# Rebalancing the shared-FFN groups between the part before the routed expert slots and the part after them, with the Vector engine's program and the combine spacing

A Trainium2 kernel in raw Bass, reviewed for correctness before it was run.

## The reference

~~~python
import numpy as np
import jax
import jax.numpy as jnp
def _softmax(x, axis=-1):
    return jax.nn.softmax(x, axis=axis)
def _gelu(x):
    return jax.nn.gelu(x, approximate=True)
def _silu(x):
    return jax.nn.silu(x)
def _sigmoid(x):
    return jax.nn.sigmoid(x)
def _layernorm(x, axis=-1, eps=1e-05):
    m = jnp.mean(x, axis=axis, keepdims=True)
    v = jnp.var(x, axis=axis, keepdims=True)
    return (x - m) / jnp.sqrt(v + eps)
def _scatter_add(tgt, idx, src, axis=0):
    return tgt.at[idx].add(src)
def _segment_sum(src, seg, n):
    return jax.ops.segment_sum(src, seg, n)
kernel_name = 'mk_xattn_ffn_d1_seqx_r4_2b2fab'
def setup_inputs(seed: int=0):
    np.random.seed(seed)
    _w = jnp.asarray
    def _rec_inputs():
        import jax
        import jax.numpy as jnp
        _rk = jax.random.key(seed)
        x = -0.0002928 + 1 * jax.random.normal(jax.random.fold_in(_rk, 1), (16, 128, 256), jnp.float32)
        _lenS = 128 - jax.random.randint(jax.random.fold_in(_rk, 7), (16,), 0, max(1, 128 // 4) + 1, jnp.int32)
        _lenS2 = 128 - jax.random.randint(jax.random.fold_in(_rk, 8), (16,), 0, max(1, 128 // 4) + 1, jnp.int32)
        _ctx_1024P = jax.random.normal(jax.random.fold_in(_rk, 11), (16, 16, 256), jnp.float32)
        _ctx_1024c = jax.random.dirichlet(jax.random.fold_in(_rk, 511), 0.3 * jnp.ones((16,), jnp.float32), (16, 128))
        _ctx_1024t = jnp.einsum('bsk,bkd->bsd', _ctx_1024c, _ctx_1024P)
        _ctx_1024t = _ctx_1024t * jax.lax.rsqrt(jnp.mean(jnp.square(_ctx_1024t)) + 1e-12) * 0.953939
        ctx_1024 = -1.39393e-06 + 0.999914 * (_ctx_1024t + 0.3 * jax.random.normal(jax.random.fold_in(_rk, 611), (16, 128, 256), jnp.float32))
        _validS = jnp.arange(128)[None, :] < _lenS[:, None]
        _validS2 = jnp.arange(128)[None, :] < _lenS2[:, None]
        _causal = jnp.tril(jnp.ones((128, 128), dtype=bool))
        mask_Bx1x1xS2_ik0 = jnp.where(jnp.broadcast_to(_validS2[:, None, None, :], (16, 1, 1, 128)), 0, 1).astype(jnp.int32)
        mask_1x1xSxS2_ik0 = jnp.where(jnp.broadcast_to(_validS2[0:1, None, None, :], (1, 1, 128, 128)), 0, 1).astype(jnp.int32)
        return (x, ctx_1024, mask_Bx1x1xS2_ik0, mask_1x1xSxS2_ik0)
    x, ctx_1024, mask_Bx1x1xS2_ik0, mask_1x1xSxS2_ik0 = _rec_inputs()
    def _L0_xattn_setup():
        import jax, jax.numpy as jnp
        import numpy as np
        E, H = (256, 16)
        N, S, T = (2, 512, 512)
        key = jax.random.key(seed)
        ks = jax.random.split(key, 8)
        scale = 1.0 / np.sqrt(E)
        q = jax.random.normal(ks[0], (N, S, E), dtype=jnp.float32)
        k = jax.random.normal(ks[1], (N, T, E), dtype=jnp.float32)
        v = jax.random.normal(ks[2], (N, T, E), dtype=jnp.float32)
        pad_mask = jax.random.randint(ks[3], (N, 1, 1, T), 0, 2, dtype=jnp.int32)
        subsq_mask = jnp.tril(jnp.ones((S, T), dtype=jnp.int32))[None, None]
        Wq = jax.random.normal(ks[4], (E, E), dtype=jnp.float32) * scale
        Wk = jax.random.normal(ks[5], (E, E), dtype=jnp.float32) * scale
        Wv = jax.random.normal(ks[6], (E, E), dtype=jnp.float32) * scale
        bq = jnp.zeros((E,), dtype=jnp.float32)
        bk = jnp.zeros((E,), dtype=jnp.float32)
        bv = jnp.zeros((E,), dtype=jnp.float32)
        return {'query': q, 'key': k, 'value': v, 'pad_mask': pad_mask, 'subsq_mask': subsq_mask, 'Wq': Wq, 'bq': bq, 'Wk': Wk, 'bk': bk, 'Wv': Wv, 'bv': bv}
    _L0_xattn_all = _L0_xattn_setup()
    _L0_xattn_in = {k: v for k, v in _L0_xattn_all.items() if k in ('Wq', 'bq', 'Wk', 'bk', 'Wv', 'bv')}
    del _L0_xattn_all
    def _L0_ffn_setup():
        import jax, jax.numpy as jnp
        import numpy as np
        D = 256
        E = 12
        HS = 2 * D
        HR = 3 * D
        TAU = 1.5
        def _geglu(h):
            a, g = jnp.split(h, 2, axis=-1)
            return a * jax.nn.gelu(g, approximate=False)
        key = jax.random.key(seed)
        ks = jax.random.split(key, 12)
        def xavier(k, shape):
            fan_in, fan_out = (shape[-2], shape[-1])
            lim = jnp.sqrt(6.0 / (fan_in + fan_out))
            return jax.random.uniform(k, shape, jnp.float32, -lim, lim)
        x = jax.random.normal(ks[0], (2, 256, D), jnp.float32)
        Ws1 = xavier(ks[1], (D, 2 * HS))
        bs1 = jnp.zeros((2 * HS,), jnp.float32)
        Ws2 = xavier(ks[2], (HS, D))
        bs2 = jnp.zeros((D,), jnp.float32)
        We1 = xavier(ks[3], (E, D, 2 * HR))
        be1 = jnp.zeros((E, 2 * HR), jnp.float32)
        We2 = xavier(ks[4], (E, HR, D))
        be2 = jnp.zeros((E, D), jnp.float32)
        Wr = xavier(ks[5], (D, E))
        br = jnp.zeros((E,), jnp.float32)
        return {'x': x, 'Ws1': Ws1, 'bs1': bs1, 'Ws2': Ws2, 'bs2': bs2, 'We1': We1, 'be1': be1, 'We2': We2, 'be2': be2, 'Wr': Wr, 'br': br}
    _L0_ffn_all = _L0_ffn_setup()
    _L0_ffn_in = {k: v for k, v in _L0_ffn_all.items() if k in ('Ws1', 'bs1', 'Ws2', 'bs2', 'We1', 'be1', 'We2', 'be2', 'Wr', 'br')}
    del _L0_ffn_all
    return {'x': x, 'ctx_1024': ctx_1024, 'mask_Bx1x1xS2_ik0': mask_Bx1x1xS2_ik0, 'mask_1x1xSxS2_ik0': mask_1x1xSxS2_ik0, 'L0_xattn_Wq': _L0_xattn_in['Wq'], 'L0_xattn_bq': _L0_xattn_in['bq'], 'L0_xattn_Wk': _L0_xattn_in['Wk'], 'L0_xattn_bk': _L0_xattn_in['bk'], 'L0_xattn_Wv': _L0_xattn_in['Wv'], 'L0_xattn_bv': _L0_xattn_in['bv'], 'L0_ffn_Ws1': _L0_ffn_in['Ws1'], 'L0_ffn_bs1': _L0_ffn_in['bs1'], 'L0_ffn_Ws2': _L0_ffn_in['Ws2'], 'L0_ffn_bs2': _L0_ffn_in['bs2'], 'L0_ffn_We1': _L0_ffn_in['We1'], 'L0_ffn_be1': _L0_ffn_in['be1'], 'L0_ffn_We2': _L0_ffn_in['We2'], 'L0_ffn_be2': _L0_ffn_in['be2'], 'L0_ffn_Wr': _L0_ffn_in['Wr'], 'L0_ffn_br': _L0_ffn_in['br']}
def reference(x, ctx_1024, mask_Bx1x1xS2_ik0, mask_1x1xSxS2_ik0, L0_xattn_Wq, L0_xattn_bq, L0_xattn_Wk, L0_xattn_bk, L0_xattn_Wv, L0_xattn_bv, L0_ffn_Ws1, L0_ffn_bs1, L0_ffn_Ws2, L0_ffn_bs2, L0_ffn_We1, L0_ffn_be1, L0_ffn_We2, L0_ffn_be2, L0_ffn_Wr, L0_ffn_br):
    import jax
    import jax.numpy as jnp
    def _L0_xattn_ref(query, key, value, pad_mask, subsq_mask, Wq, bq, Wk, bk, Wv, bv):
        import jax, jax.numpy as jnp
        import numpy as np
        E, H = (256, 16)
        N, S, T = (2, 512, 512)
        n, s, e = query.shape
        t = value.shape[1]
        d = e // H
        q = (query @ Wq.T + bq).reshape(n, s, H, d).transpose(0, 2, 1, 3)
        k = (key @ Wk.T + bk).reshape(n, t, H, d).transpose(0, 2, 1, 3)
        v = (value @ Wv.T + bv).reshape(n, t, H, d).transpose(0, 2, 1, 3)
        att = jnp.einsum('bhsd,bhtd->bhst', q, k) / jnp.sqrt(jnp.float32(d))
        att = jnp.where(pad_mask == 0, jnp.float32(-1000000000.0), att)
        att = jnp.where(subsq_mask == 0, jnp.float32(-1000000000.0), att)
        prob = jax.nn.softmax(att, axis=-1)
        out = jnp.einsum('bhst,bhtd->bhsd', prob, v)
        return out.transpose(0, 2, 1, 3).reshape(n, s, e)
    def _L0_ffn_ref(x, Ws1, bs1, Ws2, bs2, We1, be1, We2, be2, Wr, br):
        import jax, jax.numpy as jnp
        import numpy as np
        D = 256
        E = 12
        HS = 2 * D
        HR = 3 * D
        TAU = 1.5
        def _geglu(h):
            a, g = jnp.split(h, 2, axis=-1)
            return a * jax.nn.gelu(g, approximate=False)
        B, T, Dm = x.shape
        xf = x.reshape(-1, Dm)
        ys = _geglu(xf @ Ws1 + bs1) @ Ws2 + bs2
        logits = (xf @ Wr + br) / TAU
        top_val, top_idx = jax.lax.top_k(logits, 2)
        top_w = jax.nn.softmax(top_val, axis=-1)
        onehot = jax.nn.one_hot(top_idx, E, dtype=x.dtype)
        w = jnp.einsum('nke,nk->ne', onehot, top_w)
        h = jnp.einsum('nd,edh->enh', xf, We1) + be1[:, None, :]
        act = _geglu(h)
        yE = jnp.einsum('enh,ehd->end', act, We2) + be2[:, None, :]
        yr = jnp.einsum('end,ne->nd', yE, w)
        return (ys + yr).reshape(B, T, Dm)
    x = x + _L0_xattn_ref(_layernorm(x, axis=-1), ctx_1024, ctx_1024, mask_Bx1x1xS2_ik0, mask_1x1xSxS2_ik0, L0_xattn_Wq, L0_xattn_bq, L0_xattn_Wk, L0_xattn_bk, L0_xattn_Wv, L0_xattn_bv)
    x = x + _L0_ffn_ref(_layernorm(x, axis=-1), L0_ffn_Ws1, L0_ffn_bs1, L0_ffn_Ws2, L0_ffn_bs2, L0_ffn_We1, L0_ffn_be1, L0_ffn_We2, L0_ffn_be2, L0_ffn_Wr, L0_ffn_br)
    return x
_drawn_inputs = setup_inputs
def setup_inputs(seed=0):
    import zlib
    import numpy as np
    out = dict(_drawn_inputs(seed))
    spreads = {'L0_xattn_bq': (0.0, 0.1),
     'L0_xattn_bk': (0.0, 0.1),
     'L0_xattn_bv': (0.0, 0.1),
     'L0_ffn_bs1': (0.0, 0.1),
     'L0_ffn_bs2': (0.0, 0.1),
     'L0_ffn_be1': (0.0, 0.1),
     'L0_ffn_be2': (0.0, 0.1),
     'L0_ffn_br': (0.0, 0.1)}
    factors = {}
    for name, (base, spread) in spreads.items():
        noise = np.random.default_rng([zlib.crc32(name.encode()), seed]).standard_normal(out[name].shape)
        drawn = base * np.exp(spread * noise) if base else spread * noise
        out[name] = jnp.asarray(drawn.astype(out[name].dtype))
    for name, factor in factors.items():
        out[name] = (out[name] * factor).astype(out[name].dtype)
    return out
~~~

## The kernel before

This version passed the check below.

Parts that the change does not touch are left out, as marked.

~~~python
import math
import concourse.bass as bass
from concourse import mybir
P = 128
B, S, D = 16, 128, 256
H, HD = 16, 16
N = B * S
PAIRS = B // 2
E = 12
HR, HS = 3 * D, 2 * D
KC = D // P
TAU = 1.5
EPS = 1e-5
FILL = -1e30
TILES = N // P
SLOTS = (2 * N + (P - 1) * E + (E - 2)) // P
RING = 3
W1R, W2R = KC * 2 * HR, (HR // P) * D
W1S, W2S = KC * 2 * HS, (HS // P) * D
SLOT_W = 2 * (W1R + W2R)
VW = 2 * HD
BIAS_W = 2 * HR + D
ROWS = E + 4
SHARED_ROW, V_ROW, K_ROW, Q_ROW = E, E + 1, E + 2, E + 3
C_ID = 0
C_EVEN = P
C_ODD = C_EVEN + 1
C_LOB = C_ODD + 1
C_ROW = C_LOB + 1
C_RANK = C_ROW + 1
C_PART = C_RANK + E
C_STEP = C_PART + 1
C_REGION = C_STEP + E - 1
C_ALL = C_REGION + E
C_UP = C_ALL
REGION = N
REGIONS = E + 1
def build(nc, x_d, ctx_d, pad_d, sub_d, wq_d, wk_d, wv_d, bias_d, bst_d, tab_d, ws1_d, ws2_d, w1_d,
# ... lines 39 to 41 left out
    ALU, ACT, AX = mybir.AluOpType, mybir.ActivationFunctionType, mybir.AxisListType
    vec, act, pool, pe_ = nc.vector, nc.scalar, nc.gpsimd, nc.tensor
    rows_in = nc.dram_tensor("rows_in", (REGIONS * REGION, D), f32, kind="Internal").ap()
    rows_out = nc.dram_tensor("rows_out", (SLOTS * P, D), f32, kind="Internal").ap()
# ... lines 46 to 177 left out
    pick2 = put("pick2", [P, TILES, E], f32, rt)
    chosen = put("chosen", [P, TILES, E], bf16, rt)
    before_b = put("before_b", [P, 2, E], bf16, rt)
    before_f = put("before_f", [P, E], f32, rt)
    assert rt[0] <= offset_of["xgh"]
    rt = [offset_of["up_bias"] + BIAS_W * 4]
    eq = put("eq", [P, TILES, E], f32, rt)
    cnt_i = put("cnt_i", [P, E], i32, rt)
    cnt_s = put("cnt_s", [P, E], i32, rt)
    tiles_e = put("tiles_e", [P, E], f32, rt)
    cum_e = put("cum_e", [P, E], f32, rt)
    assert rt[0] <= offset_of["mask_b"]
    rt = [offset_of["mask_b"]]
    past = put("past", [P, 3, E - 1], f32, rt)
    assert rt[0] <= offset_of["up_bias"] + 2 * BIAS_W * 4
    ga = [ring_at + SLOT_W * 4]
    gath = put("gath", [P, TILES, 2, D], f32, ga)
    ident = const[:, C_ID:C_ID + P]
    ps_s = nc.alloc_psum_tensor("ps_s", [P, 4, 512], f32)
    ps_t = nc.alloc_psum_tensor("ps_t", [P, 2, 512], f32)
    ps_o = nc.alloc_psum_tensor("ps_o", [P, 512], f32)
    ps_x = nc.alloc_psum_tensor("ps_x", [P, 512], f32)
    step_bank = [ps_x[:, :], ps_t[:, 1, :]]
    sum_bank = [ps_t[:, 0, 0:D], ps_o[:, 0:D]]
    hid_bank = [ps_t[:, 0, 0:D], ps_t[:, 1, 0:D], ps_s[:, 3, 0:D]]
    def sem(name):
        return nc.alloc_semaphore(name)
    ident_in, const_in, x_in, x_next_in, x_third_in, x_rest_in, ctx_in, ctx_next_in, wq_in, wk_in, wv_in = map(sem, (
        "ident_in", "const_in", "x_in", "x_next_in", "x_third_in", "x_rest_in", "ctx_in", "ctx_next_in",
        "wq_in", "wk_in", "wv_in"))
    bias_in, mask_in, pad_rest_in, zero_out, shared_in = map(sem, (
        "bias_in", "mask_in", "pad_rest_in", "zero_out", "shared_in"))
    masks_ready, wk_hi, wq_hi, wv_hi, wk_lo, wq_lo, wv_lo = map(sem, (
        "masks_ready", "wk_hi", "wq_hi", "wv_hi", "wk_lo", "wq_lo", "wv_lo"))
    bias_cut_done, bias_ready, cut_ready, c_hi, c_split = map(sem, (
        "bias_cut_done", "bias_ready", "cut_ready", "c_hi", "c_split"))
    scores_ready, shifted, maxed, exp_done, pt_ready, pt_copied, pv_done, normed = map(sem, (
        "scores_ready", "shifted", "maxed", "exp_done", "pt_ready", "pt_copied", "pv_done", "normed"))
    ot_copied, ot_ready = sem("ot_copied"), sem("ot_ready")
    added, idents_ready, setup_ready = sem("added"), sem("idents_ready"), sem("setup_ready")
    router_in, upper_in = sem("router_in"), sem("upper_in")
    v_ones = sem("v_ones")
    xb_ready, xb_hi, xb_free, ln1_var, ln1_rs, ln2_var, ln2_rs, xn1_ready, xn2_ready, xn2_saved = map(sem, (
        "xb_ready", "xb_hi", "xb_free", "ln1_var", "ln1_rs", "ln2_var", "ln2_rs", "xn1_ready",
        "xn2_ready", "xn2_saved"))
    vstep, nstep, ln1_bn, pstep, pstep2, pconv = map(sem, (
        "vstep", "nstep", "ln1_bn", "pstep", "pstep2", "pconv"))
    zero_ready = sem("zero_ready")
    chosen_ready, ranks_ready, tables_ready, rows_ready, scattered, ex_ready, gap_ready = map(sem, (
        "chosen_ready", "ranks_ready", "tables_ready", "rows_ready", "scattered", "ex_ready", "gap_ready"))
    out_rows_ready = sem("out_rows_ready")
    slots_ready, rows_spread = sem("slots_ready"), sem("rows_spread")
    weights_ready, wstep = sem("weights_ready"), sem("wstep")
    xt_ready, xt_hi, xt_lo = map(sem, ("xt_ready", "xt_hi", "xt_lo"))
    xrow_in = [sem("xrow_in0"), sem("xrow_in1")]
    y_out = [sem("y_out0"), sem("y_out1")]
    up_ready = [sem(f"up_ready{i}") for i in range(3)]
    up_copied = [sem(f"up_copied{i}") for i in range(3)]
    first_bias_in, up_bias_in = sem("first_bias_in"), sem("up_bias_in")
    gelu_done = [sem(f"gelu_done{i}") for i in range(3)]
    hid_done = [sem(f"hid_done{i}") for i in range(3)]
    ht_ready = [sem(f"ht_ready{i}") for i in range(3)]
    ht_hi = [sem(f"ht_hi{i}") for i in range(3)]
    ht_lo = [sem(f"ht_lo{i}") for i in range(3)]
    y_ready, y_done, shared_bias_in = map(sem, (
        "y_ready", "y_done", "shared_bias_in"))
    y_half = sem("y_half")
    xg_ready, xg_hi, xg_lo, chunk_up, gated, hidden, hidden_hi, hidden_lo, down_done, sums_ready, sums_done = map(sem, (
        "xg_ready", "xg_hi", "xg_lo", "chunk_up", "gated", "hidden", "hidden_hi", "hidden_lo",
        "down_done", "sums_ready", "sums_done"))
    raw1_in, raw2_in, conv_hi, converted = map(sem, ("raw1_in", "raw2_in", "conv_hi", "converted"))
    gathered = [sem(f"gathered{t}") for t in range(TILES)]
    combined, stored = sem("combined"), sem("stored")
    HI = ["k", "q", "xT"]
    FIRST = ["xT", "k", "q", "v"]
    HI_FIRST = [s for s in FIRST if s in HI]
    first_bank = [ps_s[:, 0, :], ps_x[:, :], ps_s[:, 1, :], ps_t[:, 1, :]]
    def keys_of(km, a):
        return km[:, a, :, :, :].rearrange("p r b t -> p (r b t)")
    MASK_A, MASK_B = 2, 8
    BATCHES = ((0, 8), (8, 12), (12, 16))
    BATCH_OF = {PAIRS - 2: 0, PAIRS - 1: 1}
    def batch_in(p):
        return BATCH_OF.get(p) if isinstance(p, int) else None
    def order(p, first, last):
        if last:
            return ["r", "l", "n"]
        if first:
            return ["xT", "k", "q", "v", "xT"]
        if isinstance(p, int) and p == 1:
            return ["k", "q", "v", "xT"]
        if isinstance(p, int) and p == PAIRS - 2:
            return ["r", "k", "q", "v", "l", "n", "R", "L"]
        return ["r", "k", "q", "v", "l", "xT"]
    def base_of(p, first):
        if first:
            return len(FIRST)
        if isinstance(p, int) and p in (1, PAIRS - 1):
            return len(FIRST) + 5 if p == 1 else base_of(PAIRS - 2, False) + 8
        return 6 * p + len(FIRST) - 3
    def index_of(s, p, first, last, again=False):
        todo = order(p, first, last)
        return base_of(p, first) + (todo.index(s, todo.index(s) + 1) if again else todo.index(s))
    def bank_of(s, p, first, last, again=False):
        return index_of(s, p if isinstance(p, int) else 0, first, last, again) % 2
    def hi_index(s, p, first, again=False):
        if first:
            return len(HI_FIRST) + (["xT", "k", "q", "xT"].index(s, 1 if again else 0))
        return len(HI_FIRST) + 4 + (p - 1) * 3 + HI.index(s)
    def each_pair(eng, body):
        body(0, 0, True, False)
        body(1, 1, False, False)
        with eng.Fori(0, (PAIRS - 4) // 2) as i:
            body(i * 2 + 2, 0, False, False)
            body(i * 2 + 3, 1, False, False)
        body(PAIRS - 2, 0, False, False)
        body(PAIRS - 1, 1, False, True)
    UNITS = 4 * PAIRS
    PIECES = HR // D
    CHUNKS = HS // P
    FRONT_G = 3
    GROUPS = TILES // 2
    FRONT = 2 * FRONT_G
    BACK_PLACE = E % RING
    BACK_CHUNKS = CHUNKS * (GROUPS - FRONT_G)
    def chunk(g, c):
        return CHUNKS * g + c
    def chunk_buf(g, c):
        return chunk(g - FRONT_G if g >= FRONT_G else g, c) % 3
    FILLS, FILL_ROWS = REGIONS, REGION // P
    FILLS_FIRST = FILLS - 2 * (PAIRS - 4)
    OUT_ROWS = E // (PAIRS - 4)
    LAST_R = base_of(PAIRS - 1, False)
    PAIR_STEPS_END = base_of(PAIRS - 1, False) + len(order(PAIRS - 1, False, True))
    block = nc.Block()
    with block:
        @block.sync
        def _(sp):
            def load_ctx(pp):
                sp.dma_start(c_raw[:, :, :], ctx_d[:, bass.ds(pp * 256, 256)].rearrange("(c p) n -> p c n", p=P))\
                    .then_inc(ctx_in, 16)
            load_ctx(0)
            sp.dma_start(x_all[:, 0:2 * D].rearrange("p (t d) -> p t d", d=D),
                         x_d[0:2 * P, :].rearrange("(t p) d -> p t d", p=P)).then_inc(x_in, 16)
            sp.dma_start(wq_raw[:, :, :], wq_d.rearrange("(c p) n -> p c n", p=P)).then_inc(wq_in, 16)
            sp.dma_start(const[:, P:], const_d[:, P:C_ALL]).then_inc(const_in, 16)
            sp.dma_start(sub_b[:, :], sub_d).then_inc(mask_in, 16)
            sp.dma_start(pad_b[:, 0:MASK_A * S], pad_d[0:MASK_A * S].partition_broadcast(P)).then_inc(mask_in, 16)
            sp.dma_start(wv_raw[:, :, :], wv_d.rearrange("(c p) n -> p c n", p=P)).then_inc(wv_in, 16)
            sp.dma_start(bias_raw[:, :], tab_d).then_inc(bias_in, 16)
            sp.dma_start(x_all[:, 2 * D:4 * D].rearrange("p (t d) -> p t d", d=D),
                         x_d[2 * P:4 * P, :].rearrange("(t p) d -> p t d", p=P)).then_inc(x_next_in, 16)
            sp.dma_start(ctx_next[:, :, :], ctx_d[:, 256:512].rearrange("(c p) n -> p c n", p=P)).then_inc(ctx_next_in, 16)
            sp.dma_start(x_all[:, 4 * D:6 * D].rearrange("p (t d) -> p t d", d=D),
                         x_d[4 * P:6 * P, :].rearrange("(t p) d -> p t d", p=P)).then_inc(x_third_in, 16)
            sp.dma_start(pad_b[:, MASK_A * S:], pad_d[MASK_A * S:].partition_broadcast(P)).then_inc(pad_rest_in, 16)
            sp.dma_start(x_all[:, 6 * D:].rearrange("p (t d) -> p t d", d=D),
                         x_d[6 * P:, :].rearrange("(t p) d -> p t d", p=P)).then_inc(x_rest_in, 16)
            sp.dma_start(upper[:, :], const_d[:, C_UP:]).then_inc(upper_in, 16)
            sp.dma_start(wr[:, :, :], wr_d.rearrange("(c p) n -> p c n", p=P)).then_inc(router_in, 16)
            sp.dma_start(br[:, :], br_d.partition_broadcast(P)).then_inc(router_in, 16)
            sp.wait_ge(c_split, 1)
            load_ctx(2)
            sp.wait_ge(wk_lo, 1)
            sp.wait_ge(wq_lo, 1)
            sp.wait_ge(wv_lo, 1)
            sp.dma_start(stage1[:, 0:W1S].rearrange("p (c n) -> p c n", c=KC),
                         ws1_d.rearrange("(c p) n -> p c n", p=P)).then_inc(shared_in, 16)
            sp.dma_start(stage2[:, 0:W2S].rearrange("p (c n) -> p c n", n=D),
                         ws2_d.rearrange("(c p) n -> p c n", p=P)).then_inc(shared_in, 16)
            sp.dma_start(bst[:, :], bst_d).then_inc(shared_bias_in, 16)
            def fill(c):
                sp.dma_start(rows_in[bass.ds(c * FILL_ROWS * P, FILL_ROWS * P), :]
                             .rearrange("(p r) d -> p (r d)", p=P).rearrange("p (r n) -> p r n", n=2 * D),
                             y_row[:, :, :].rearrange("p (o t) d -> p o (t d)", o=1).broadcast_to([P, FILL_ROWS // 2, 2 * D]))\
                    .then_inc(zero_out, 16)
            def fill_out(c):
                sp.dma_start(rows_out[bass.ds(c * OUT_ROWS * P + (SLOTS - E) * P, OUT_ROWS * P), :]
                             .rearrange("(p r) d -> p (r d)", p=P).rearrange("p (r n) -> p r n", n=D),
                             y_row[:, 0:1, :].broadcast_to([P, OUT_ROWS, D])).then_inc(zero_out, 16)
            sp.wait_ge(zero_ready, 1)
            fill(0)
            def save_xn2(q):
                sp.wait_ge(xn2_ready, q + 1)
                sp.dma_start(xn2_all[:, bass.ds(q * 2 * D, 2 * D)], xn2p[:, :, :].rearrange("p t d -> p (t d)")).then_inc(xn2_saved, 16)
            def pair(p, first):
                if first:
                    sp.wait_ge(c_split, 3)
                    load_ctx(3)
                    for c in range(1, FILLS_FIRST):
                        fill(c)
                else:
                    save_xn2(p - 1)
                    sp.wait_ge(c_split, p + 3)
                    load_ctx(p + 3)
                    for k in range(2):
                        fill(p * 2 + (FILLS_FIRST - 2 + k))
                    fill_out(p - 1)
            pair(0, True)
            with sp.Fori(1, PAIRS - 3) as p:
                pair(p, False)
            save_xn2(PAIRS - 4)
            for q in range(PAIRS - 3, PAIRS):
                save_xn2(q)
            def row_of(s):
                return sp.value_load(tab_row[0:1, bass.ds(s, 1)], min_val=0, max_val=(REGIONS * REGION // P - 1) * P)
            def load_slot(s, par):
                row = row_of(s)
                if not (isinstance(s, int) and s < 2):
                    sp.wait_ge(xt_ready, s - 1)
                sp.dma_start(xrow[:, par, :], rows_in[bass.ds(row, P), :]).then_inc(xrow_in[par], 16)
            def store_y(s, par):
                sp.wait_ge(y_done, s + 1)
                sp.dma_start(rows_out[bass.ds(s * P, P), :], y_row[:, par, :]).then_inc(y_out[par], 16)
            sp.wait_ge(xn2_saved, 16 * PAIRS)
            sp.wait_ge(scattered, 16 * 2 * TILES)
            sp.dma_start(xrow[:, 0, :], rows_in[0:P, :]).then_inc(xrow_in[0], 16)
            sp.wait_ge(tables_ready, 1)
            for s in range(1, 3):
                load_slot(s, s % 2)
            assert (SLOTS - 3) % 2 == 0
            with sp.Fori(0, (SLOTS - 3) // 2) as i:
                for k in range(2):
                    load_slot(i * 2 + (3 + k), (3 + k) % 2)
                    store_y(i * 2 + k, k)
            for i in range(3):
                store_y(SLOTS - 3 + i, (SLOTS - 3 + i) % 2)
            for t in range(TILES):
                sp.wait_ge(combined, 2 * (t + 1))
                sp.dma_start(out_d[t * P:(t + 1) * P, :], x_all[:, t * D:(t + 1) * D]).then_inc(stored, 16)
            sp.wait_ge(stored, 16 * TILES)
        @block.tensor
        def _(pe):
            def transposes(dst, src, n):
                for c in range(KC):
                    for b in range(n):
                        last = pe_.transpose(dst[:, (c * n + b) * P:(c * n + b + 1) * P],
                                             src[:, b, c * P:(c + 1) * P], ident)
                return last
            def step(s, pp, par, idx, bank, first=False, parts=(0, 1)):
                if not first and 0 in parts:
# ... lines 419 to 515 left out
            SPIN = 1
# ... lines 517 to 733 left out
            SH, RANKS_IN = RING - 1, 1
            TURN = 10
# ... lines 736 to 824 left out
        def _(sc):
# ... lines 826 to 1020 left out
            ATURN = 6
# ... lines 1022 to 1046 left out
        def _(ve):
# ... lines 1048 to 1236 left out
            def rank_step(idx, bank, batch):
                ve.wait_ge(xb_ready, idx + 1)
                ve.wait_ge(xb_free, idx)
                positions(step_bank[bank], batch).then_inc(xb_free, 1)
            def x_group_lo(g):
                ve.wait_ge(xg_hi, g + 1)
                vec.tensor_tensor(xgl[:, :, :], ps_x[:, :].rearrange("p (c n) -> p c n", c=KC),
                                  xgh[:, :, :].bitcast(f32), ALU.subtract).then_inc(xg_lo, 1)
            def last_pair(p):
# ... lines 1246 to 1248 left out
                residual(p - 1, 1)
                x_group_lo(0)
                softmax_shift(p * 4 + 2, 2, p * 2 + 1)
                softmax_shift(p * 4 + 3, 3, p * 2 + 1)
# ... lines 1253 to 1314 left out
            LAST = len(BATCHES) - 1
# ... lines 1316 to 1349 left out
                chain(vec.tensor_tensor(past[:, 2, :], past[:, 0, :], tiles_e[:, 0:E - 1], ALU.mult))
                chain(vec.tensor_reduce(slot_col[:, :], past[:, :, :], AX.X, ALU.add))
                chain(vec.scalar_tensor_tensor(slot_f[:, :], slot_col[:, 2:3], -1.0, part, ALU.mult, ALU.add))
                vec.scalar_tensor_tensor(slot_col[:, 2:3], slot_col[:, 0:1], float(REGION // P), slot_f[:, :],
                                         ALU.mult, ALU.add).then_inc(slots_ready, 1)
                chain(vec.tensor_tensor(base_e[:, :], cum_e[:, :], tiles_e[:, :], ALU.subtract))
                chain(vec.scalar_tensor_tensor(base_e[:, :], base_e[:, :], float(P), const[:, C_REGION:C_REGION + E],
                                               ALU.mult, ALU.subtract))
            def slot_tables():
                ve.wait_ge(rows_spread, 1)
                expert, place, row = (ps_t[:, 1, j * SLOTS:(j + 1) * SLOTS] for j in range(3))
                vec.tensor_scalar(tab_out[:, :], tab_half[:, :], 16.0, None, ALU.mult)
                vec.tensor_scalar(tab_row[:, :], row, float(P), None, ALU.mult)
                vec.tensor_copy(tab_ring[:, :], place)
                vec.tensor_scalar(tab_need[:, :], expert, 2.0, None, ALU.add).then_inc(tables_ready, 1)
            def chunk_gate(g, c):
                b = chunk_buf(g, c)
                ve.wait_ge(gated, chunk(g, c) + 1)
                if g == FRONT_G and c < PIECES:
                    ve.wait_ge(ht_ready[b], SLOTS)
                elif chunk(g, c) >= 3:
                    ve.wait_ge(hidden_lo, chunk(g, c) - 2)
                vec.scalar_tensor_tensor(ag[b][:, 0, :], ps_s[:, c, 0:D], bst[:, c:c + 1], ag[b][:, 1, :],
                                         ALU.add, ALU.mult).then_inc(hidden, 1)
            def hidden_low(g, c):
                b = chunk_buf(g, c)
                ve.wait_ge(hidden_hi, chunk(g, c) + 1)
                vec.tensor_tensor(hTl[b][:, :, :], ag[b][:, 0, :].rearrange("p (t n) -> p t n", t=2),
                                  hTh[b][:, :, :].bitcast(f32), ALU.subtract).then_inc(hidden_lo, 1)
            def sums(g):
                ve.wait_ge(sums_ready, g + 1)
                for t in range(2):
                    a = x_all[:, (2 * g + t) * D:(2 * g + t + 1) * D]
                    last = vec.tensor_tensor(a, sum_bank[t], a, ALU.add)
                last.then_inc(sums_done, 1)
            def add_bias(s, i, place):
                cols = slice(i * 2 * D, (i + 1) * 2 * D)
                bias = up_bias[:, bass.ds(place, 1), cols].rearrange("p o n -> p (o n)")
                ve.wait_ge(up_ready[i], s + 1)
                if not (isinstance(s, int) and s == 0):
                    ve.wait_ge(ht_ready[i], s)
                vec.tensor_tensor(ag[i][:, :, :].rearrange("p a n -> p (a n)"), ps_s[:, i, :], bias, ALU.add)\
                    .then_inc(up_copied[i], 1)
            def gate(s, i):
                ve.wait_ge(gelu_done[i], s + 1)
                vec.tensor_tensor(ag[i][:, 0, :], ag[i][:, 0, :], ps_s[:, i, D:2 * D], ALU.mult).then_inc(hid_done[i], 1)
            def hid_lo(s, i):
                ve.wait_ge(ht_hi[i], s + 1)
                vec.tensor_tensor(hTl[i][:, :, :], hid_bank[i].rearrange("p (c n) -> p c n", c=2),
                                  hTh[i][:, :, :].bitcast(f32), ALU.subtract).then_inc(ht_lo[i], 1)
            def x_lo(s):
                ve.wait_ge(xt_hi, s + 1)
                vec.tensor_tensor(xTl[:, :, :], ps_x[:, 0:D].rearrange("p (c n) -> p c n", c=KC),
                                  xTh[:, :, :].bitcast(f32), ALU.subtract).then_inc(xt_lo, 1)
            def y_low(s, place):
                bias = up_bias[:, bass.ds(place, 1), 2 * HR:BIAS_W].rearrange("p o n -> p (o n)")
                ve.wait_ge(y_ready, s + 1)
                vec.tensor_tensor(y_lo[:, :], ps_o[:, D:2 * D], bias, ALU.add).then_inc(y_half, 1)
            def y_copy(s, par, turn):
                if not (isinstance(turn, int) and turn == 0):
                    ve.wait_ge(y_out[par], 16 * turn)
                ve.wait_ge(y_half, s + 1)
                vec.tensor_tensor(y_row[:, par, :], ps_o[:, 0:D], y_lo[:, :], ALU.add).then_inc(y_done, 1)
            def ring_place(s):
                return ve.value_load(tab_ring[0:1, bass.ds(s, 1)], min_val=0, max_val=RING - 1)
            def tile(s, par, turn, prev, place, last=False):
                hid_lo(s - 1, 0)
                add_bias(s, 0, place)
                hid_lo(s - 1, 1)
                gate(s, 0)
                add_bias(s, 1, place)
                hid_lo(s - 1, 2)
                gate(s, 1)
                add_bias(s, 2, place)
                if last:
                    x_group_lo(FRONT_G)
                else:
                    x_lo(s + 1)
                gate(s, 2)
                following = None if last else ring_place(s + 1)
                y_low(s - 1, prev)
                y_copy(s - 1, par, turn)
                return following
            ln2_apply(PAIRS - 2)
            norm(PAIRS - 1, 0)
            residual(PAIRS - 1, 0)
            choose(0, 1)
            choose(1, 1)
            ve.wait_ge(shared_bias_in, 16)
            norm(PAIRS - 1, 1)
            residual(PAIRS - 1, 1)
            router("l", PAIRS - 2, LAST_R + 1, 1)
            chunk_gate(0, 0)
            chunk_gate(0, 1)
            rank_step(LAST_R + 2, 1, 1)
            hidden_low(0, 0)
            hidden_low(0, 1)
            chunk_gate(0, 2)
            chunk_gate(0, 3)
            ln2_apply(PAIRS - 1)
            ve.wait_ge(xb_free, LAST_R + 3)
            row_numbers(1)
            x_group_lo(1)
            hidden_low(0, 2)
            router("l", PAIRS - 1, PAIR_STEPS_END + 1, 1)
            ve.wait_ge(xb_free, PAIR_STEPS_END + 2)
            choose(0, LAST)
            hidden_low(0, 3)
            choose(1, LAST)
            chunk_gate(1, 0)
            chunk_gate(1, 1)
            last_positions()
            row_numbers(LAST)
            hidden_low(1, 0)
            sums(0)
            hidden_low(1, 1)
            chunk_gate(1, 2)
            hidden_low(1, 2)
            tile_counts()
            slot_columns()
            x_group_lo(2)
            chunk_gate(1, 3)
            hidden_low(1, 3)
            chunk_gate(2, 0)
            sums(1)
            hidden_low(2, 0)
            slot_tables()
            chunk_gate(2, 1)
            hidden_low(2, 1)
            chunk_gate(2, 2)
            hidden_low(2, 2)
            chunk_gate(2, 3)
            hidden_low(2, 3)
            x_lo(0)
            out_places()
            out_rows()
            ve.wait_ge(first_bias_in, 16)
            add_bias(0, 0, 0)
            sums(FRONT_G - 1)
            gate(0, 0)
            add_bias(0, 1, 0)
            gate(0, 1)
            add_bias(0, 2, 0)
            x_lo(1)
            gate(0, 2)
            ve.wait_ge(tables_ready, 1)
            def tiles(first, last, prev, place):
                for s in range(first, last):
                    following = tile(s, (s - 1) % 2, (s - 1) // 2, prev, place, s == SLOTS - 1)
                    prev, place = place, following
                return prev, place
            VTURN = 12
            ahead = (SLOTS - 3) % VTURN + 1
            assert ahead % 2
            prev, place = tiles(1, 3, ring_place(0), ring_place(1))
            tiles(3, ahead, prev, place)
            with ve.Fori(0, (SLOTS - 3) // VTURN) as i:
                prev, place = ring_place(i * VTURN + (ahead - 1)), ring_place(i * VTURN + ahead)
                for k in range(VTURN):
                    following = tile(i * VTURN + (ahead + k), k % 2, i * (VTURN // 2) + (ahead - 1 + k) // 2, prev, place)
                    prev, place = place, following
            tiles(SLOTS - 2, SLOTS, ring_place(SLOTS - 3), ring_place(SLOTS - 2))
            def combine(t):
                ve.wait_ge(gathered[t], 32)
                if t == 0:
                    ve.wait_ge(weights_ready, 1)
                ve.wait_ge(sums_done, t // 2 + 1)
                a = x_all[:, t * D:(t + 1) * D]
                for k in range(2):
                    vec.scalar_tensor_tensor(a, gath[:, t, k, :], w_top[:, k, t:t + 1], a, ALU.mult, ALU.add)\
                        .then_inc(combined, 1)
                    ve.wait_ge(combined, 2 * t + k + 1)
            def after_chunk(t):
                return (5 * t) // 4 + 4
            BETWEEN = [t for t in range(TILES - 2) if after_chunk(t) < CHUNKS * (GROUPS - FRONT_G)]
            def combine_behind(g, c):
                for t in BETWEEN:
                    if after_chunk(t) == CHUNKS * (g - FRONT_G) + c:
                        combine(t)
            hid_lo(SLOTS - 1, 0)
            hid_lo(SLOTS - 1, 1)
            hid_lo(SLOTS - 1, 2)
            chunk_gate(FRONT_G, 0)
            chunk_gate(FRONT_G, 1)
            y_low(SLOTS - 1, ring_place(SLOTS - 1))
            y_copy(SLOTS - 1, (SLOTS - 1) % 2, (SLOTS - 1) // 2)
            chunk_gate(FRONT_G, 2)
            for g in range(FRONT_G, GROUPS):
                if g == FRONT_G:
                    for c in range(PIECES):
                        hidden_low(g, c)
                else:
                    chunk_gate(g, 0)
                    hidden_low(g, 0)
                    chunk_gate(g, 1)
                    sums(g - 1)
                    hidden_low(g, 1)
                    combine_behind(g, 0)
                    chunk_gate(g, 2)
                    hidden_low(g, 2)
                    combine_behind(g, 1)
                if g + 1 < GROUPS:
                    x_group_lo(g + 1)
                if g > FRONT_G:
                    combine_behind(g, 2)
                chunk_gate(g, 3)
                hidden_low(g, 3)
                combine_behind(g, 3)
            sums(GROUPS - 1)
            for t in range(len(BETWEEN), TILES):
                combine(t)
        @block.gpsimd
        def _(gp):
            def rstd(var_sem, out_sem, mv, ve_t, rs_t, q, step_sem):
                gp.wait_ge(var_sem, q + 1)
                pool.tensor_tensor(ve_t[:, :], mv[:, :, 1], eps[:, :], ALU.add).then_inc(step_sem, 1)
                gp.wait_ge(step_sem, q + 1)
                pool.tensor_tensor(rs_t[:, :], ve_t[:, :], half[:, :], ALU.pow).then_inc(out_sem, 1)
            def convert(src, hi_ap, lo_ap, count, between=None):
                n = src.shape[1]
                for c in range(0, n, PIECE):
                    last = pool.tensor_scalar(hi_ap[:, c:c + PIECE], src[:, c:c + PIECE], 1.0, 0.0, ALU.mult, ALU.add)
                last.then_inc(conv_hi, 1)
                gp.wait_ge(conv_hi, count)
                for c in range(0, n, PIECE):
                    if between and c == PIECE:
                        between()
                    last = pool.tensor_tensor(lo_ap[:, c:c + PIECE], src[:, c:c + PIECE],
                                              hi_ap[:, c:c + PIECE].bitcast(f32), ALU.subtract)
                return last
            def convert_down(src, both_ap, count):
                both = both_ap.rearrange("p (c h n) -> p c h n", h=2, n=D)
                raw = src.rearrange("p (c n) -> p c n", n=D)
                for c in range(0, raw.shape[1], 2):
                    last = pool.tensor_scalar(both[:, c:c + 2, 0, :], raw[:, c:c + 2, :], 1.0, 0.0, ALU.mult, ALU.add)
                last.then_inc(conv_hi, 1)
                gp.wait_ge(conv_hi, count)
                for c in range(0, raw.shape[1], 2):
                    last = pool.tensor_tensor(both[:, c:c + 2, 1, :], raw[:, c:c + 2, :],
                                              both[:, c:c + 2, 0, :].bitcast(f32), ALU.subtract)
                return last
            SH, PIECE = RING - 1, 512
            def split_ctx(q):
                raw = ctx_next if q == 1 else c_raw
                if q == 1:
                    gp.wait_ge(ctx_next_in, 16)
                else:
                    gp.wait_ge(ctx_in, 16 * max(q, 1))
                if q >= 2:
                    gp.wait_ge(xb_free, index_of("v", q - 3, q == 3, False) + 1 if q > 2 else FIRST.index("v") + 1)
                hi, lo = cTh[q % 2], cTl[q % 2]
                pool.tensor_scalar(hi[:, :, :], raw[:, :, :], 1.0, 0.0, ALU.mult, ALU.add).then_inc(c_hi, 1)
                gp.wait_ge(c_hi, q + 1)
                pool.tensor_tensor(lo[:, :, :], raw[:, :, :], hi[:, :, :].bitcast(f32), ALU.subtract).then_inc(c_split, 1)
            def normalise_x(q):
                rstd(ln1_var, ln1_rs, mv1, ve1, rs1, q, pstep)
                gp.wait_ge(ln1_rs, q + 1)
                if q:
                    gp.wait_ge(xb_ready, first_step("xT", q - 1) + 1)
                for b in range(2):
                    last = pool.tensor_scalar(xn1[:, b, :], x_all[:, (2 * q + b) * D:(2 * q + b + 1) * D], mv1[:, b, 0:1],
                                              rs1[:, b:b + 1], ALU.subtract, ALU.mult)
                last.then_inc(xn1_ready, 1)
            def first_step(s, q):
                if q == 0:
                    return FIRST.index(s)
                if s == "xT":
                    return index_of(s, max(q - 2, 0), q <= 2, False, q == 2)
                return index_of(s, q - 1, q == 1, False)
            split_ctx(0)
            gp.wait_ge(setup_ready, 1)
            rstd(ln1_var, ln1_rs, mv1, ve1, rs1, 0, pstep)
            gp.wait_ge(xn1_ready, 1)
            gp.wait_ge(wv_hi, 1)
            pool.tensor_tensor(wvl[:, :, :], wv_raw[:, :, :], wvh[:, :, :].bitcast(f32), ALU.subtract).then_inc(wv_lo, 1)
            normalise_x(1)
            split_ctx(1)
            shared_w1 = stage1[:, 0:W1S]
            def shared_up_hi():
                gp.wait_ge(shared_in, 32)
                for c in range(0, W1S, PIECE):
                    last = pool.tensor_scalar(ring[:, SH, c:c + PIECE], shared_w1[:, c:c + PIECE], 1.0, 0.0, ALU.mult, ALU.add)
                last.then_inc(conv_hi, 1)
            def shared_up_lo(c0, c1):
                gp.wait_ge(conv_hi, 1)
                for c in range(c0, c1, PIECE):
                    pool.tensor_tensor(ring[:, SH, W1S + c:W1S + c + PIECE], shared_w1[:, c:c + PIECE],
                                       ring[:, SH, c:c + PIECE].bitcast(f32), ALU.subtract)
            def shared_down():
                convert_down(stage2[:, 0:W2S], ring[:, SH, 2 * W1S:2 * W1S + 2 * W2S], 2).then_inc(converted, 1)
            def load_raw1(e):
                gp.dma_start(stage1[:, :].rearrange("p (c n) -> p c n", c=KC),
                             w1_d[e, :, :].rearrange("(c p) n -> p c n", p=P)).then_inc(raw1_in, 16)
            def load_raw2(e):
# ... lines 1644 to 1797 left out
def kernel(**inputs):
# ... lines 1799 to 1841 left out
    args = [nc.dram_tensor(f"in_{n}", a.shape, mybir.dt.from_np(a.dtype), kind="ExternalInput").ap()
            for n, a in arrays.items()]
    out = nc.dram_tensor("out_0", (N, D), mybir.dt.float32, kind="ExternalOutput").ap()
# ... lines 1845 to 1848 left out
~~~

## The change

The shared FFN runs over eight groups of two token tiles. Some groups run before the 43 routed slots, while routing is computed, and the rest run afterwards beside the weighted combine. This version puts two groups in front instead of three, so the expert slots can start sooner. The Vector program loses its third front group, and the combines are spread over the longer back part, at three back chunks for every two tiles.

~~~diff
--- before.py
+++ after.py
@@ -294,9 +294,9 @@
         body(PAIRS - 1, 1, False, True)
     UNITS = 4 * PAIRS
     PIECES = HR // D
     CHUNKS = HS // P
-    FRONT_G = 3
+    FRONT_G = 2
     GROUPS = TILES // 2
     FRONT = 2 * FRONT_G
     BACK_PLACE = E % RING
     BACK_CHUNKS = CHUNKS * (GROUPS - FRONT_G)
@@ -1466,21 +1466,11 @@
             chunk_gate(1, 2)
             hidden_low(1, 2)
             tile_counts()
             slot_columns()
-            x_group_lo(2)
             chunk_gate(1, 3)
             hidden_low(1, 3)
-            chunk_gate(2, 0)
-            sums(1)
-            hidden_low(2, 0)
             slot_tables()
-            chunk_gate(2, 1)
-            hidden_low(2, 1)
-            chunk_gate(2, 2)
-            hidden_low(2, 2)
-            chunk_gate(2, 3)
-            hidden_low(2, 3)
             x_lo(0)
             out_places()
             out_rows()
             ve.wait_ge(first_bias_in, 16)
@@ -1519,9 +1509,9 @@
                     vec.scalar_tensor_tensor(a, gath[:, t, k, :], w_top[:, k, t:t + 1], a, ALU.mult, ALU.add)\
                         .then_inc(combined, 1)
                     ve.wait_ge(combined, 2 * t + k + 1)
             def after_chunk(t):
-                return (5 * t) // 4 + 4
+                return (3 * t) // 2 + 4
             BETWEEN = [t for t in range(TILES - 2) if after_chunk(t) < CHUNKS * (GROUPS - FRONT_G)]
             def combine_behind(g, c):
                 for t in BETWEEN:
                     if after_chunk(t) == CHUNKS * (g - FRONT_G) + c:
~~~

## The check

The check is the build for the chip, then a run in the instruction-level simulator with its race detector on. The run must end, and the outputs must be finite and agree with the reference within bounds. The ways it can end:

A. it passes
B. a data race: two accesses to the same memory (SBUF, PSUM or DRAM) that nothing orders, a PSUM bank conflict among them
C. a semaphore race: a wait that different increments can meet, or an increment or clear that is not ordered with a wait and can change what the wait sees
D. deadlock or hang: instructions wait on each other for ever, whether the build finds the cycle, the simulator stops, or the run times out
E. NaN or inf turns up in an output or on the way
F. wrong values: finite, but they differ from the reference by more than the check allows
G. a read of memory that was never written or still holds another tile's data, or an access out of bounds
H. the build refuses the kernel: no space, an operand or instruction that the hardware rules do not allow, or a check of the builder such as low-precision accumulation
I. the chip stops the program with an error

## The review, before the run

Constants: `TILES`=16, `GROUPS`=8, `CHUNKS`=4, `PIECES`=3, `SLOTS`=43. With `FRONT_G = 2`, front chunks are 0..7, back chunks are 8..31, and `BACK_CHUNKS` is 24.

**Counts on Vector.**
- `chunk_gate` runs 0..7, then 8, 9, 10 after the slots, then 11..31. Each chunk occurs once, in order, so `gated`, `hidden` and `hidden_lo` keep absolute meaning.
- `hidden_low` also runs 0..31, once each.
- `x_group_lo`: 0 in `last_pair`, 1 in front, 2 through `x_group_lo(FRONT_G)` in the last tile, then 3..7 through `x_group_lo(g + 1)`.
- `sums`: the literal `sums(1)` is gone, but `sums(FRONT_G - 1)` after `add_bias(0, 0, 0)` is now group 1. The back loop gives 2..6, and the tail gives 7. Nothing is missing or doubled.

**Three-buffer rotation.** Eight front chunks are not a multiple of three, so a plain `chunk(g, c) % 3` would start the back at buffer 2. `chunk_buf` restarts at `g - FRONT_G`, so chunks 8, 9, 10 use buffers 0, 1, 2. This matches `ht_ready[b] >= SLOTS` for `c < PIECES`. Chunk 11 uses buffer 0 and waits `hidden_lo >= 9`, which covers chunk 8. The three-chunk distance holds afterwards.

**Front to slot handover.** The last front chunks 5, 6, 7 leave buffers 2, 0, 1. `add_bias(0, i, 0)` overwrites `ag[i]` without an `ht_ready` wait. Vector has already passed `hidden_low(1, 3)`, which waits `hidden_hi >= 8`, so ScalarE's reads are over.

**PSUM.** `sum_bank[0]` and `hid_bank[0]` are the same bank. `sums(1)` still precedes `gate(0, 0)`, so it reads before the first hidden transpose that `hid_done[0]` can release. `slot_tables` reads `ps_t[:, 1, :]`, which is also `hid_bank[1]`, and it precedes `gate(0, 1)`. Under the Trainium skill's PSUM page, different engines in one bank and quadrant must be kept apart; these gates do that.

**Routing tables.** `slot_columns` raises `slots_ready` before `chunk_gate(1, 3)`. `slot_tables` waits `rows_spread` only after `hidden_low(1, 3)`. A TensorE spread anywhere after the ups of chunk (1, 2) and before the ups of slot 0 can be satisfied. A spread before (1, 2) or after slot 0's ups would close a cycle. The removed calls carry no `chain` increments, so Vector's step counting is unchanged.

**Combine.** `after_chunk(t) = (3*t)//2 + 4` gives 4, 5, 7, 8, 10, 11, 13, 14, 16, 17, 19, 20, 22, 23. All 14 values are below 24, and every one falls on a `combine_behind` call.
- `sums(g - 1)` runs before `combine_behind(g, 0)`. The tight cases are t=10 at index 19 (g=6, needs sums 5) and t=12 at index 22 (g=7, needs sums 6). Both are already done.
- Tiles 14 and 15 follow `sums(7)`.
- Tiles stay ascending, so `combined >= 2*(t+1)` in the store loop names the right tile.
- The first combine comes after `y_copy(SLOTS - 1)`, so waiting for gathers does not hold back the final slot store.

**Memory and numerics.** The `put` calls shown and the PSUM allocations precede `FRONT_G`, so their layout does not move. `gath` sits from ring place 1, and `BACK_PLACE` is 0; neither changes. Per-token arithmetic is the same.

**Least trust.** The TensorE, ScalarE and much of the GpSimd programs are not shown and do not change. A literal group 2 in their front would process it twice or miscount `xg_ready` and `sums_ready`, most likely a hang. A spread tied to a literal group-2 chunk would do the same. Against this, `chunk_buf`'s front/back split is redundant at `FRONT_G = 3`, since 12 is divisible by 3. `FRONT` and `BACK_CHUNKS` are also derived from `FRONT_G`. Both suggest the other engines are written for a variable front.

Chances: A 0.63, B 0.08, C 0.03, D 0.19, E 0.01, F 0.03, G 0.01, H 0.02, I 0.00.

Forecast: A

## The result

The version passed the check. It also gave the right result on a Trainium2 chip.

## An earlier try

An earlier version of this change deadlocked:

~~~text
DeadlockException: Deadlock detected!
simulate(): machine quiescent with 7 timeline(s) still parked — deadlock:
  core 0 I-415: parked on SemWait { wait: SyncWait { sync_type: semaphore, id: 238, ant_name: Some("combined"), wait_mode: sem_ge_imm, wait_value: Some(26), wait_reg: None }, receive_overhead_ns: 0 }
  core 0 I-4944: parked on SemWait { wait: SyncWait { sync_type: semaphore, id: 214, ant_name: Some("hidden_lo"), wait_mode: sem_ge_imm, wait_value: Some(29), wait_reg: None }, receive_overhead_ns: 12 }
  core 0 I-5877: parked on SemWait { wait: SyncWait { sync_type: semaphore, id: 212, ant_name: Some("hidden"), wait_mode: sem_ge_imm, wait_value: Some(29), wait_reg: None }, receive_overhead_ns: 4 }
  core 0 I-8282: parked on SemWait { wait: SyncWait { sync_type: semaphore, id: 217, ant_name: Some("sums_done"), wait_mode: sem_ge_imm, wait_value: Some(7), wait_reg: None }, receive_overhead_ns: 7 }
  core 0 I-8284: parked on DeviceAcquire { device: Engine { engine: DVE, component: WAIT_STAGE }, role: OTHER, parts: DeviceParts { mask: 65535, mode: 0 } }
[cut]
~~~

From that version to this one:

~~~diff
--- before.py
+++ after.py
@@ -1504,19 +1504,19 @@
                 if t == 0:
                     ve.wait_ge(weights_ready, 1)
                 ve.wait_ge(sums_done, t // 2 + 1)
                 a = x_all[:, t * D:(t + 1) * D]
                 for k in range(2):
                     vec.scalar_tensor_tensor(a, gath[:, t, k, :], w_top[:, k, t:t + 1], a, ALU.mult, ALU.add)\
                         .then_inc(combined, 1)
                     ve.wait_ge(combined, 2 * t + k + 1)
             def after_chunk(t):
-                return (5 * t) // 4 + 4
+                return (3 * t) // 2 + 4
             BETWEEN = [t for t in range(TILES - 2) if after_chunk(t) < CHUNKS * (GROUPS - FRONT_G)]
             def combine_behind(g, c):
                 for t in BETWEEN:
                     if after_chunk(t) == CHUNKS * (g - FRONT_G) + c:
                         combine(t)
             hid_lo(SLOTS - 1, 0)
             hid_lo(SLOTS - 1, 1)
             hid_lo(SLOTS - 1, 2)
             chunk_gate(FRONT_G, 0)
~~~

## Which parts matter

Each of these was run through the same check:

- the change without its part at lines 298 to 298 (from `FRONT_G = 3`) of the kernel before: deadlocked ("DeadlockException: Deadlock detected! / simulate(): machine quiescent with 14 timeline(s) still parked — deadlock: /   core 0 I-2147: parked on SemWait { wait: SyncWait { sync_type: semaphore, id: 209, ant_name: Some("xg_lo"), wait_mode: sem_ge_imm, wait_value: Some(3), wait_reg: None }, receive_overhead_ns: 12 }")
- the change without its part at lines 1470 to 1482 (from `x_group_lo(2)`) of the kernel before: deadlocked ("DeadlockException: Deadlock detected! / simulate(): machine quiescent with 22 timeline(s) still parked — deadlock: /   core 0 I-2146: parked on DeviceAcquire { device: Engine { engine: PE, component: WAIT_STAGE }, role: OTHER, parts: DeviceParts { mask: 65535, mode: 0 } }")
- the change without its part at lines 1523 to 1523 (from `return (5 * t) // 4 + 4`) of the kernel before: deadlocked ("DeadlockException: Deadlock detected! / simulate(): machine quiescent with 7 timeline(s) still parked — deadlock: /   core 0 I-415: parked on SemWait { wait: SyncWait { sync_type: semaphore, id: 238, ant_name: Some("combined"), wait_mode: sem_ge_imm, wait_value: Some(26), wait_reg: None }, receive_overhead_ns: 0 }")

## Why

It holds because `FRONT_G`, Vector's written-out front and the combine spacing all changed together. Each run with one of the three left out deadlocked.

**Combine spacing, the tightest place.** `combine(t)` waits `ve.wait_ge(sums_done, t // 2 + 1)`, so `sums(t // 2)` must already have run. Vector raises `sums_done` itself, in its own program order. In the back loop, `sums(g - 1)` stands after `chunk_gate(g, 1)` and before `combine_behind(g, 0)`. A combine in trip `g` is therefore safe only if `t // 2 <= g - 1`. In back-chunk index this reads `after_chunk(t) >= 4 * (t // 2 + 1 - FRONT_G)`.

With `FRONT_G = 2` and `(3 * t) // 2 + 4`:
- t=8 is at 16 and needs 12.
- t=10 is at 19 and needs 16.
- t=12 is at 22 and needs 20.
- t=13 is at 23 and needs 20.

All 14 values lie below 24, and tiles 14 and 15 follow `sums(GROUPS - 1)`.

**The earlier try.** It kept `(5 * t) // 4 + 4`, which puts t=12 at index 19. That is g=6, c=3, so `combine_behind(6, 3)` calls `combine(12)`, which waits `sums_done >= 7`. The seventh increment comes from `sums(6)`. On the same engine that call stands later, in trip g=7 after `chunk_gate(7, 1)`. Vector waits for an increment it would make itself further down.

The message agrees:
- One instruction is parked on `sums_done` at 7.
- `combined` at 26 is the store loop's `2 * (t + 1)` for t=12.
- `hidden` and `hidden_lo` at 29 belong to chunk 28, which is (7, 0), also behind the parked wait.

By the same count, t=12 is the only tile that breaks. At `FRONT_G = 3` the old spacing was sound: t=12 needed 16 and had 19.

**Front constant.** Leaving `FRONT_G = 3` with the short Vector front parked an instruction on `xg_lo` at 3. The third increment should come from `x_group_lo(2)`. In that mixture Vector has no such call, and its third call is `x_group_lo(FRONT_G)` in the last tile, after the other slots. This fits a waiter that takes its number of front groups from the constant; its program is not printed.

**Vector's front.** Leaving the group-2 calls in place under `FRONT_G = 2` also deadlocked. The first left-over call, `x_group_lo(2)`, waits `xg_hi >= 3` before slot work begins on Vector. Even past it, `chunk_gate(2, 0)` would meet `g == FRONT_G` and wait `ht_ready[0] >= 43`, ahead of `add_bias(0, 0, 0)` in Vector's own order. The printed line names only a PE wait stage, so which of these waits held first is not settled.

**The calls that remain.** `sums(FRONT_G - 1)` becomes group 1 and replaces the removed `sums(1)`. It reads `ps_t[:, 0, 0:D]` before `gate(0, 0)` raises `hid_done[0]`. It also reads `ps_o[:, 0:D]` before every `gate(0, i)`, and slot 0's down product into `ps_o` needs the hidden values that those gates produce; TensorE's own waits are not printed. `chunk_buf` restarts at the back, so chunks 8, 9 and 10 use buffers 0, 1 and 2, matching `ht_ready[b]`. A plain `chunk(g, c) % 3` would start them at buffer 2; not run.

The evidence does not settle whether the new split is faster.

## On a chip

The version gave the right result on a Trainium2 chip, so nothing is left open for that run. By the Trainium skill's PSUM page the hardware does not hold back two engines that meet in one bank and quadrant, so carrying a simulator pass without conflicts over to a chip rests on the semaphores also ordering those accesses under the chip's own timing.

## The review in hindsight

The forecast was right. The step that decided it was the combine check: "The tight cases are t=10 at index 19 (g=6, needs sums 5) and t=12 at index 22 (g=7, needs sums 6)". That is the requirement the earlier try broke, where t=12 sat at index 19.

The review also named the right remaining risk, a literal group 2 in another engine's front that would hang. Its argument from `chunk_buf` and the derived `FRONT` and `BACK_CHUNKS` pointed the right way. The run with `FRONT_G = 3` kept, parked on `xg_lo` at 3, supports it.

Two small gaps remain. The review did not put the old spacing through the new constant, so it did not say that the third hunk is needed for the kernel to end. It also discussed `sum_bank[0]` against `hid_bank[0]` but passed over `sum_bank[1]`, which shares `ps_o` with the slot output; on Vector every `gate(0, i)` comes after `sums(FRONT_G - 1)`, and slot 0's output is computed from what those gates produce, so its write should follow that read, though TensorE's waits are not printed.

## What to carry to other kernels

When a constant that splits work into "before" and "after" moves, recompute every formula that places one step relative to another, not only the calls that name the constant. For a wait whose increment comes from the same engine, write both positions as indices in that engine's program and check the smallest slack over all trips; one tile out of sixteen was enough to deadlock here. Written-out calls for a group that changes sides must change together with the constant, as the left-out runs show for group 2.
